# A change to a kernel

A Trainium2 kernel in Tile for eight cores. Each change is traced through the code before it is run; then its result is given, and at the end why.

## The reference

~~~python
import numpy as np
import jax
import jax.numpy as jnp
def _softmax(x, axis=-1):
    return jax.nn.softmax(x, axis=axis)
def _gelu(x):
    return jax.nn.gelu(x, approximate=True)
def _silu(x):
    return jax.nn.silu(x)
def _sigmoid(x):
    return jax.nn.sigmoid(x)
def _layernorm(x, axis=-1, eps=1e-05):
    m = jnp.mean(x, axis=axis, keepdims=True)
    v = jnp.var(x, axis=axis, keepdims=True)
    return (x - m) / jnp.sqrt(v + eps)
def _scatter_add(tgt, idx, src, axis=0):
    return tgt.at[idx].add(src)
def _segment_sum(src, seg, n):
    return jax.ops.segment_sum(src, seg, n)
kernel_name = 'mk_seq_postln_d1_jaxref_r8_422bff'
def setup_float32(seed: int=0):
    np.random.seed(seed)
    _w = jnp.asarray
    def _L0_attn_setup():
        import jax, jax.numpy as jnp
        import numpy as np
        B, T, C, R = (8, 128, 128, 64)
        EPS = 1e-05
        key = jax.random.key(0)
        ks = jax.random.split(key, 8)
        x = jax.random.normal(ks[0], (B, T, C), dtype=jnp.float32)
        W_attn = jax.random.normal(ks[1], (3 * C, C), dtype=jnp.float32) * 0.02
        W_proj = jax.random.normal(ks[2], (C, C), dtype=jnp.float32) * 0.02
        lora_attn_A = jax.random.normal(ks[3], (C, R), dtype=jnp.float32) * 0.02
        lora_attn_B = jax.random.normal(ks[4], (R, 3 * C), dtype=jnp.float32) * 0.02
        lora_proj_A = jax.random.normal(ks[5], (C, R), dtype=jnp.float32) * 0.02
        lora_proj_B = jax.random.normal(ks[6], (R, C), dtype=jnp.float32) * 0.02
        bn_gamma = jnp.ones((3 * C,), dtype=jnp.float32)
        bn_beta = jnp.zeros((3 * C,), dtype=jnp.float32)
        return {'x': x, 'W_attn': W_attn, 'W_proj': W_proj, 'lora_attn_A': lora_attn_A, 'lora_attn_B': lora_attn_B, 'lora_proj_A': lora_proj_A, 'lora_proj_B': lora_proj_B, 'bn_gamma': bn_gamma, 'bn_beta': bn_beta}
    _L0_attn_in = _L0_attn_setup()
    def _L0_ffn_setup():
        import jax, jax.numpy as jnp
        import numpy as np
        B, L, D = (4, 256, 128)
        E, K, S = (8, 2, 2)
        F = 176
        SCALE = 1.0
        INIT = 0.02
        def _swiglu(x, wg, wu, wd):
            return jax.nn.silu(x @ wg) * (x @ wu) @ wd
        key = jax.random.key(0)
        ks = jax.random.split(key, 8)
        return {'hidden_states': jax.random.normal(ks[0], (B, L, D), jnp.float32), 'gate_w': jax.random.normal(ks[1], (D, E), jnp.float32) * INIT, 'exp_gate': jax.random.normal(ks[2], (E, D, F), jnp.float32) * INIT, 'exp_up': jax.random.normal(ks[3], (E, D, F), jnp.float32) * INIT, 'exp_down': jax.random.normal(ks[4], (E, F, D), jnp.float32) * INIT, 'sh_gate': jax.random.normal(ks[5], (S, D, F), jnp.float32) * INIT, 'sh_up': jax.random.normal(ks[6], (S, D, F), jnp.float32) * INIT, 'sh_down': jax.random.normal(ks[7], (S, F, D), jnp.float32) * INIT}
    _L0_ffn_in = _L0_ffn_setup()
    _d = {'L0_attn_x': _L0_attn_in['x'], 'L0_attn_W_attn': _L0_attn_in['W_attn'], 'L0_attn_W_proj': _L0_attn_in['W_proj'], 'L0_attn_lora_attn_A': _L0_attn_in['lora_attn_A'], 'L0_attn_lora_attn_B': _L0_attn_in['lora_attn_B'], 'L0_attn_lora_proj_A': _L0_attn_in['lora_proj_A'], 'L0_attn_lora_proj_B': _L0_attn_in['lora_proj_B'], 'L0_attn_bn_gamma': _L0_attn_in['bn_gamma'], 'L0_attn_bn_beta': _L0_attn_in['bn_beta'], 'L0_ffn_gate_w': _L0_ffn_in['gate_w'], 'L0_ffn_exp_gate': _L0_ffn_in['exp_gate'], 'L0_ffn_exp_up': _L0_ffn_in['exp_up'], 'L0_ffn_exp_down': _L0_ffn_in['exp_down'], 'L0_ffn_sh_gate': _L0_ffn_in['sh_gate'], 'L0_ffn_sh_up': _L0_ffn_in['sh_up'], 'L0_ffn_sh_down': _L0_ffn_in['sh_down']}
    _x0 = _d['L0_attn_x']
    _d['L0_attn_x'] = jax.random.normal(jax.random.fold_in(jax.random.key(0), 1), (4, 512, 128), dtype=_x0.dtype)
    del _x0
    return _d
def reference_float32(L0_attn_x, L0_attn_W_attn, L0_attn_W_proj, L0_attn_lora_attn_A, L0_attn_lora_attn_B, L0_attn_lora_proj_A, L0_attn_lora_proj_B, L0_attn_bn_gamma, L0_attn_bn_beta, L0_ffn_gate_w, L0_ffn_exp_gate, L0_ffn_exp_up, L0_ffn_exp_down, L0_ffn_sh_gate, L0_ffn_sh_up, L0_ffn_sh_down):
    def _L0_attn_ref(x, W_attn, W_proj, lora_attn_A, lora_attn_B, lora_proj_A, lora_proj_B, bn_gamma, bn_beta):
        import jax, jax.numpy as jnp
        import numpy as np
        B, T, C, R = (8, 128, 128, 64)
        EPS = 1e-05
        Bb, Tt, Cc = x.shape
        Wm_attn = W_attn + (lora_attn_A @ lora_attn_B).reshape(W_attn.shape)
        xa = jnp.einsum('btc,dc->btd', x, Wm_attn)
        mean = xa.mean(axis=(0, 1))
        var = xa.var(axis=(0, 1))
        xa = (xa - mean) * jax.lax.rsqrt(var + EPS) * bn_gamma + bn_beta
        q, k, v = jnp.split(xa, 3, axis=-1)
        scale = 1.0 / jnp.sqrt(jnp.asarray(Cc, dtype=x.dtype))
        att = jnp.einsum('btc,bsc->bts', q, k) * scale
        causal = jnp.tril(jnp.ones((Tt, Tt), dtype=bool))
        att = jnp.where(causal[None, :, :], att, -jnp.inf)
        att = jax.nn.softmax(att, axis=-1)
        y = jnp.einsum('bts,bsc->btc', att, v)
        y = jnp.einsum('btc,dc->btd', y, W_proj)
        Wm_proj = W_proj + (lora_proj_A @ lora_proj_B).reshape(W_proj.shape)
        y = jnp.einsum('btc,dc->btd', y, Wm_proj)
        return y
    def _L0_ffn_ref(hidden_states, gate_w, exp_gate, exp_up, exp_down, sh_gate, sh_up, sh_down):
        import jax, jax.numpy as jnp
        import numpy as np
        B, L, D = (4, 256, 128)
        E, K, S = (8, 2, 2)
        F = 176
        SCALE = 1.0
        INIT = 0.02
        def _swiglu(x, wg, wu, wd):
            return jax.nn.silu(x @ wg) * (x @ wu) @ wd
        Bx, Lx, Dx = hidden_states.shape
        x = hidden_states.reshape(-1, Dx)
        T = x.shape[0]
        shared = jnp.zeros_like(x)
        for i in range(sh_gate.shape[0]):
            shared = shared + _swiglu(x, sh_gate[i], sh_up[i], sh_down[i])
        logits = x @ gate_w
        probs = jax.nn.softmax(logits.astype(jnp.float32), axis=-1)
        w, sel = jax.lax.top_k(probs, K)
        w = w / jnp.sum(w, axis=-1, keepdims=True)
        w = w.astype(hidden_states.dtype)
        Wte = jnp.zeros((T, exp_gate.shape[0]), hidden_states.dtype)
        Wte = Wte.at[jnp.arange(T)[:, None], sel].add(w)
        routed = jnp.zeros_like(x)
        for e in range(exp_gate.shape[0]):
            routed = routed + Wte[:, e:e + 1] * _swiglu(x, exp_gate[e], exp_up[e], exp_down[e])
        out = shared + SCALE * routed
        return out.reshape(Bx, Lx, Dx)
    x = L0_attn_x
    x = _layernorm(x + _L0_attn_ref(x, L0_attn_W_attn, L0_attn_W_proj, L0_attn_lora_attn_A, L0_attn_lora_attn_B, L0_attn_lora_proj_A, L0_attn_lora_proj_B, L0_attn_bn_gamma, L0_attn_bn_beta), axis=-1)
    x = _layernorm(x + _L0_ffn_ref(x, L0_ffn_gate_w, L0_ffn_exp_gate, L0_ffn_exp_up, L0_ffn_exp_down, L0_ffn_sh_gate, L0_ffn_sh_up, L0_ffn_sh_down), axis=-1)
    return x
_drawn_inputs = setup_float32
def setup_float32(seed=0):
    import zlib
    import numpy as np
    out = dict(_drawn_inputs(seed))
    spreads = {'L0_attn_bn_gamma': (1.0, 0.6), 'L0_attn_bn_beta': (0.0, 0.8)}
    factors = {'L0_attn_W_attn': 5.357,
     'L0_attn_W_proj': 4.666,
     'L0_attn_lora_attn_A': 8.0,
     'L0_attn_lora_attn_B': 8.0,
     'L0_attn_lora_proj_A': 8.0,
     'L0_attn_lora_proj_B': 8.0,
     'L0_ffn_gate_w': 8.0,
     'L0_ffn_exp_gate': 8.0,
     'L0_ffn_exp_up': 8.0,
     'L0_ffn_exp_down': 8.0,
     'L0_ffn_sh_gate': 5.932,
     'L0_ffn_sh_up': 5.907,
     'L0_ffn_sh_down': 5.878}
    for name, (base, spread) in spreads.items():
        noise = np.random.default_rng([zlib.crc32(name.encode()), seed]).standard_normal(out[name].shape)
        drawn = base * np.exp(spread * noise) if base else spread * noise
        out[name] = jnp.asarray(drawn.astype(out[name].dtype))
    for name, factor in factors.items():
        out[name] = (out[name] * factor).astype(out[name].dtype)
    return out
def setup_inputs():
    return {k: jnp.asarray(v).astype(jnp.bfloat16) for k, v in setup_float32(0).items()}
def reference(**inputs):
    out = reference_float32(**{k: v.astype(jnp.float32) for k, v in inputs.items()})
    return jax.tree.map(lambda v: v.astype(jnp.bfloat16), out)
~~~

## The kernel

This version passes the check below.

~~~python
from contextlib import ExitStack
import ml_dtypes
import numpy as np
import concourse.bass as bass
from concourse import mybir
from concourse.libnrt import (
    PhysicalAddress,
    get_dma_mask_from_physical,
    logical_to_physical_core_id,
)
F32 = mybir.dt.float32
F32R = mybir.dt.float32r
BF16 = mybir.dt.bfloat16
ALU = mybir.AluOpType
ACTF = mybir.ActivationFunctionType
AX = mybir.AxisListType
POOL = mybir.EngineType.Pool
NEG = -1.0e30
EPS = 1e-5
def input_shard_spec():
    return {}
def kernel(tc, ins, outs):
    nc = tc.nc
    P = 128
    N_TOK = 2048
    E = P + 8
    x = ins["L0_attn_x"]
    out = outs[0]
    sc = 1.0 / float(np.sqrt(128.0))
    tri = np.arange(P)
    strict = np.where(tri[None, :] < tri[:, None], 0.0, NEG)
    incl = np.where(tri[None, :] <= tri[:, None], 0.0, NEG)
    mask_tab = nc.inline_tensor(np.stack([strict, incl]).astype(ml_dtypes.bfloat16), name="mask_tab")
    with ExitStack() as ctx:
        cp = ctx.enter_context(tc.tile_pool(name="const", bufs=1))
        wk = ctx.enter_context(tc.tile_pool(name="work", bufs=2))
        ps = ctx.enter_context(tc.tile_pool(name="ps", bufs=8, space=bass.MemoryType.PSUM))
        ctx.enter_context(tc.manual_schedule())
        def psum(shape, dtype=F32):
            return ps.tile(shape, dtype, tag="ps", name="ps")
        def sb(shape, dtype, name):
            return cp.tile(shape, dtype, name=name)
        mm = nc.tensor.matmul
        xs = sb([P, 8, 258], BF16, "xs")
        nc.vector.memset(xs[:, :, 0:1], 1.0)
        nc.vector.memset(xs[:, :, 257:258], 1.0)
        dummy = sb([P, 2], F32, "dummy")
        nc.vector.memset(dummy[:], 0.0)
        nc.scalar.preload_act_table_set("natural_log_exp_and_others")
        warm = sb([P, 512], BF16, "warm")
        nc.vector.memset(warm[:], 0.0)
        A1 = sb([P, 64], BF16, "A1")
        B1 = sb([64, 384], BF16, "B1")
        W3 = sb([P, 3, P], BF16, "W3")
        xv = x[:, :, :].flatten().rearrange("(p n c) -> p n c", p=P, n=8)
        nc.gpsimd.dma_start(out=B1[:], in_=ins["L0_attn_lora_attn_B"][:, :])
        nc.sync.dma_start(out=A1[:], in_=ins["L0_attn_lora_attn_A"][:, :])
        nc.sync.dma_start(out=W3[:], in_=ins["L0_attn_W_attn"][:, :].rearrange("(i t) c -> i t c", t=3))
        for m in range(0, 8, 2):
            nc.sync.dma_start(out=xs[:, m:m + 2, 1:257], in_=xv[:, m:m + 2, :])
        pid_a = nc.scalar.partition_id()
        bq = pid_a // 2
        hq = pid_a % 2
        xk = sb([P, 2, 2, P], BF16, "xk")
        xb = x[:, :, :].rearrange("b (h p j) c -> b h p j c", h=2, j=2)
        own = xb[bass.ds(bq, 1), :, :, bass.ds(hq, 1), :].rearrange("b h p j c -> p (b h j) c")
        oth = xb[bass.ds(bq, 1), :, :, bass.ds(1 - hq, 1), :].rearrange("b h p j c -> p (b h j) c")
        hold = sb([P, 1], BF16, "hold")
        nc.scalar.copy(hold[:], A1[:, 0:1])
        nc.scalar.dma_start(out=xk[:, :, 0, :], in_=own)
        nc.scalar.dma_start(out=xk[:, :, 1, :], in_=oth)
        mask = sb([P, 4, P], BF16, "mask")
        nc.scalar.dma_start(
            out=mask[:, 3, :], in_=mask_tab[bass.ds(hq, 1), :, :].rearrange("o p s -> p (o s)")
        )
        ident = sb([P, P], BF16, "ident")
        nc.gpsimd.memset(ident[:], 1.0)
        nc.gpsimd.affine_select(
            out=ident[:], in_=ident[:], compare_op=ALU.is_equal, fill=0.0, base=0, pattern=[[-1, P]],
            channel_multiplier=1,
        )
        A2 = sb([P, 64], BF16, "A2")
        B2 = sb([64, P], BF16, "B2")
        Wp = sb([P, P], BF16, "Wp")
        gbr = sb([6, P], BF16, "gbr")
        gw = sb([P, 8], BF16, "gw")
        nc.sync.dma_start(out=gbr[0:3, :], in_=ins["L0_attn_bn_gamma"][:].rearrange("(b j) -> b j", j=P))
        nc.sync.dma_start(out=gbr[3:6, :], in_=ins["L0_attn_bn_beta"][:].rearrange("(b j) -> b j", j=P))
        nc.gpsimd.dma_start(out=gw[:], in_=ins["L0_ffn_gate_w"][:, :])
        nc.gpsimd.dma_start(out=A2[:], in_=ins["L0_attn_lora_proj_A"][:, :])
        nc.gpsimd.dma_start(out=B2[:], in_=ins["L0_attn_lora_proj_B"][:, :])
        nc.gpsimd.dma_start(out=Wp[:], in_=ins["L0_attn_W_proj"][:, :])
        wg = sb([P, 1408 + 384], BF16, "wg")
        wu = sb([P, 1408 + 384], BF16, "wu")
        wd = sb([P, 14, P], BF16, "wd")
        pid_s = nc.sync.partition_id()
        mhalf = sb([P, 2], F32, "mhalf")
        nc.vector.memset(mhalf[:], -0.5)
        epst = sb([P, 1], F32, "epst")
        nc.vector.memset(epst[:], EPS)
        identf = sb([P, P], F32, "identf")
        nc.vector.memset(mask[:, 0:3, :], 0.0)
        nc.vector.memset(wg[:, 1760:1792], 0.0)
        nc.vector.memset(wu[:, 1760:1792], 0.0)
        nc.vector.memset(wd[96:128, 13, :], 0.0)
        nc.vector.tensor_copy(identf[:], ident[:])
        identr = sb([P, P], F32R, "identr")
        nc.vector.tensor_copy(identr[:], ident[:])
        cent = sb([P, E], BF16, "cent")
        nc.vector.tensor_scalar(cent[:, 0:P], ident[:], -1.0 / P, None, ALU.add)
        nc.gpsimd.affine_select(
            out=mask[:, 2, :], in_=mask[:, 2, :], compare_op=ALU.is_ge, fill=NEG, base=0, pattern=[[-1, P]],
            channel_multiplier=1,
        )
        warm_ps = psum([P, 512])
        def keep_warm(n, cols=512):
            for _ in range(n):
                mm(warm_ps[:, 0:cols], lhsT=warm[:, 0:P], rhs=warm[:, 0:cols], start=True, stop=True)
        keep_warm(3)
        keep_warm(1, 256)
        near = [sb([P, 3, 2, P], BF16, f"near{h}") for h in range(2)]
        far = [sb([P, 2, P], BF16, f"far{h}") for h in range(2)]
        cc = ctx.enter_context(
            tc.collective(
                replica_groups=[list(range(8))], shared_outs=[t[:] for t in near + far], sems=4
            )
        )
        m2_ps = psum([P, 130])
        mm(m2_ps[:], lhsT=warm[:, 0:P], rhs=warm[:, 0:130], start=True, stop=False)
        at_ps = psum([64, P], BF16)
        nc.tensor.transpose(at_ps[:], A1[:], ident[:])
        AT = sb([64, P], BF16, "AT")
        nc.vector.tensor_copy(AT[:], at_ps[:])
        wt_ps = psum([P, 384])
        wt3 = wt_ps[:].rearrange("c (i t) -> c t i", t=3)
        for s in range(3):
            mm(wt3[:, s, :], lhsT=W3[:, s, :], rhs=ident[:], start=(s == 0), stop=False)
        for s in range(3):
            mm(wt3[:, s, :], lhsT=B1[:, s * P:(s + 1) * P], rhs=AT[:], start=False, stop=(s == 2))
        WT = sb([P, 384], F32, "WT")
        nc.vector.tensor_copy(WT[:], wt_ps[:])
        WTh = sb([P, 256], BF16, "WTh")
        nc.scalar.copy(WTh[:], WT[:, 0:256])
        WTl = sb([P, 256], BF16, "WTl")
        nc.vector.tensor_sub(WTl[:], WT[:, 0:256], WTh[:])
        gb_ps = psum([P, 6], BF16)
        gb = sb([P, 2, 3], F32, "gb")
        cst = sb([P, 2], F32, "cst")
        gks = sb([P, 1], F32, "gks")
        for m in range(8):
            mm(m2_ps[:, 0:129], lhsT=xs[:, m, 1:129], rhs=xs[:, m, 0:129], start=False, stop=False)
            mm(m2_ps[:, 1:130], lhsT=xs[:, m, 129:257], rhs=xs[:, m, 129:258], start=False, stop=(m == 7))
        m2 = sb([P, 130], F32, "m2")
        nc.vector.tensor_scalar(m2[:], m2_ps[:], 1.0 / N_TOK, None, ALU.mult)
        wm_ps = psum([P, 3, P])
        for b in range(3):
            nc.tensor.transpose(wm_ps[:, b, :], WT[:, b * P:(b + 1) * P], identf[:])
        cg_ps = psum([P, 8])
        mm(cg_ps[:], lhsT=cent[:, 0:P], rhs=gw[:], start=True, stop=True)
        Wqk = sb([P, 2, P], F32, "Wqk")
        nc.scalar.copy(Wqk[:], wm_ps[:, 0:2, :])
        Wv = sb([P, P], F32, "Wv")
        Wm = [Wqk[:, 0, :], Wqk[:, 1, :], Wv[:]]
        xt_ps = psum([P, 4, P], BF16)
        for h in range(2):
            for o in range(2):
                nc.tensor.transpose(xt_ps[:, 2 * h + o, :], xk[:, h, o, :], ident[:])
        cg = sb([P, 8], F32, "cg")
        A2f = sb([P, 64], F32, "A2f")
        nc.gpsimd.tensor_copy(A2f[:], A2[:])
        nc.vector.tensor_copy(cg[:], cg_ps[:])
        st_ps = [psum([P, 130]) for _ in range(3)]
        for b in range(2):
            mm(st_ps[b][:], lhsT=WT[:, b * P:(b + 1) * P], rhs=m2[:], start=True, stop=True)
        a2_ps = psum([64, E])
        mm(a2_ps[:, 0:P], lhsT=A2[:], rhs=cent[:, 0:P], start=True, stop=True)
        mm(a2_ps[:, P:E], lhsT=A2f[:], rhs=cg[:], start=True, stop=True)
        nc.tensor.transpose(gb_ps[:], gbr[:], ident[0:6, 0:6])
        mm(st_ps[2][:], lhsT=WT[:, 2 * P:3 * P], rhs=m2[:], start=True, stop=True)
        xkT = sb([P, 2, 2, P], BF16, "xkT")
        nc.scalar.copy(xkT[:].rearrange("c h o p -> c (h o) p"), xt_ps[:])
        nc.scalar.copy(Wv[:], wm_ps[:, 2, :])
        A2T = sb([64, E], F32, "A2T")
        B2f = sb([64, P], F32, "B2f")
        pace = sb([P, 1], BF16, "pace")
        nc.scalar.copy(A2T[:], a2_ps[:])
        nc.gpsimd.tensor_copy(pace[:], xk[:, 1, 1, 0:1])
        Wpf = sb([P, P], F32, "Wpf")
        nc.gpsimd.tensor_copy(Wpf[:], Wp[:])
        nc.gpsimd.tensor_copy(B2f[:], B2[:])
        nc.gpsimd.tensor_copy(wg[:, 1408:1409], pace[:])
        cgh = cent[:, P:E]
        cgl = sb([P, 8], BF16, "cgl")
        nc.gpsimd.tensor_copy(cgh, cg[:])
        nc.gpsimd.tensor_sub(cgl[:], cg[:], cgh)
        for w, shn in ((wg, "L0_ffn_sh_gate"), (wu, "L0_ffn_sh_up")):
            nc.sync.dma_start(
                out=w[:, 1408:1760].rearrange("c (s f) -> c s f", s=2),
                in_=ins[shn][:, :, :].rearrange("s c f -> c s f"),
            )
        for w, exn in ((wg, "L0_ffn_exp_gate"), (wu, "L0_ffn_exp_up")):
            nc.sync.dma_start(
                out=w[:, 0:1408].rearrange("c (e f) -> c e f", e=8),
                in_=ins[exn][:, :, :].rearrange("e c f -> c e f"),
            )
        shd = ins["L0_ffn_sh_down"][:, :, :].rearrange("s f d -> (s f) d")
        nc.sync.dma_start(out=wd[:, 11:13, :], in_=shd[0:256, :].rearrange("(k p) d -> p k d", p=P))
        nc.sync.dma_start(out=wd[0:96, 13, :], in_=shd[256:352, :])
        nc.sync.dma_start(
            out=wd[:, 0:11, :],
            in_=ins["L0_ffn_exp_down"][:, :, :].flatten().rearrange("(p k d) -> p k d", p=P, k=11),
        )
        q_ps = psum([P, 2, P])
        mm(q_ps[:], lhsT=WTh[:, 0:P], rhs=xkT[:, :, 0, :], start=True, stop=False)
        mm(q_ps[:], lhsT=WTl[:, 0:P], rhs=xkT[:, :, 0, :], start=False, stop=True)
        k_ps = [psum([P, 2, P]) for _ in range(2)]
        def keys(h):
            mm(k_ps[h][:], lhsT=WTh[:, P:2 * P], rhs=xkT[:, h, :, :], start=True, stop=False)
            mm(k_ps[h][:], lhsT=WTl[:, P:2 * P], rhs=xkT[:, h, :, :], start=False, stop=True)
        wpt_ps = psum([P, E])
        mm(wpt_ps[:, 0:P], lhsT=Wp[:], rhs=cent[:, 0:P], start=True, stop=False)
        mm(wpt_ps[:, P:E], lhsT=Wpf[:], rhs=cg[:], start=False, stop=False)
        mm(wpt_ps[:], lhsT=B2f[:], rhs=A2T[:], start=False, stop=True)
        keys(0)
        keys(1)
        nmean = sb([P, 3], F32, "nmean")
        msq = sb([P, 3], F32, "msq")
        ex2 = sb([P, 3], F32, "ex2")
        var = sb([P, 3], F32, "var")
        rst = sb([P, 3], F32, "rst")
        junk = [sb([P, P], F32, f"junk{b}") for b in range(3)]
        def second(b):
            nc.vector.tensor_tensor_reduce(
                out=junk[b][:], in0=st_ps[b][:, 1:129], in1=Wm[b], scale=1.0, scalar=EPS, op0=ALU.mult,
                op1=ALU.add, accum_out=ex2[:, b:b + 1],
            )
        def first(b):
            nc.vector.tensor_reduce(
                out=nmean[:, b:b + 1], in_=st_ps[b][:, 0:130:129], axis=AX.X, op=ALU.add, negate=True
            )
        def variance(b):
            nc.vector.tensor_scalar(
                var[:, b:b + 1], ex2[:, b:b + 1], msq[:, b:b + 1], EPS, ALU.subtract, ALU.max
            )
        second(0)
        first(0)
        first(1)
        second(1)
        nc.vector.tensor_mul(msq[:, 0:2], nmean[:, 0:2], nmean[:, 0:2])
        nc.vector.tensor_copy(gb[:].rearrange("p a b -> p (a b)"), gb_ps[:])
        variance(0)
        variance(1)
        nc.vector.tensor_scalar(gks[:], gb[:, 0, 1:2], sc, None, ALU.mult)
        first(2)
        second(2)
        nc.vector.tensor_mul(msq[:, 2:3], nmean[:, 2:3], nmean[:, 2:3])
        nc.vector.tensor_mul(cst[:, 0:1], gks[:], gb[:, 0, 0:1])
        nc.vector.tensor_mul(cst[:, 1:2], gks[:], gb[:, 1, 0:1])
        variance(2)
        qc = sb([P, 2, P], F32, "qc")
        lnv = sb([P, 2], F32, "lnv")
        nc.scalar.activation(lnv[:], var[:, 0:2], ACTF.Ln)
        nc.scalar.activation(qc[:, 0, :], q_ps[:, 0, :], ACTF.Identity, bias=nmean[:, 0:1], scale=1.0)
        nc.scalar.activation(rst[:, 0:2], lnv[:], ACTF.Exp, scale=-0.5)
        c10 = sb([P, 2], F32, "c10")
        nc.gpsimd.tensor_tensor(rst[:, 2:3], var[:, 2:3], mhalf[:, 0:1], ALU.pow)
        WpT = sb([P, E], F32, "WpT")
        nc.scalar.copy(WpT[:], wpt_ps[:])
        kT = sb([P, 2, 2 * P], F32, "kT")
        nc.scalar.copy(kT[:, 0, :], k_ps[0][:].rearrange("c o p -> c (o p)"))
        nc.scalar.activation(qc[:, 1, :], q_ps[:, 1, :], ACTF.Identity, bias=nmean[:, 0:1], scale=1.0)
        nc.scalar.copy(kT[:, 1, :], k_ps[1][:].rearrange("c o p -> c (o p)"))
        s0_ps = psum([P, 2, P])
        s1_ps = psum([P, 4, P])
        mm(s0_ps[:], lhsT=ident[:], rhs=mask[:, 2:4, :], start=True, stop=False)
        nc.vector.scalar_tensor_tensor(
            out=c10[:, 0:1], in0=rst[:, 0:1], scalar=rst[:, 1:2], in1=cst[:, 0:1], op0=ALU.mult, op1=ALU.mult
        )
        nc.vector.tensor_mul(c10[:, 1:2], rst[:, 1:2], cst[:, 1:2])
        qs = [sb([P, P], F32, "qs0"), sb([P, P], F32, "qs1")]
        nc.vector.tensor_scalar(qs[0][:], qc[:, 0, :], c10[:, 0:1], c10[:, 1:2], ALU.mult, ALU.add)
        nc.scalar.activation(qs[1][:], qc[:, 1, :], ACTF.Identity, bias=c10[:, 1:2], scale=c10[:, 0:1])
        MT = sb([P, E], F32, "MT")
        mt_ps = psum([P, E])
        mm(mt_ps[:], lhsT=Wpf[:], rhs=WpT[:], start=True, stop=True)
        mm(s1_ps[:], lhsT=ident[:], rhs=mask[:], start=True, stop=False)
        av = sb([P, 2], F32, "av")
        aMT = sb([P, E], F32, "aMT")
        bbc = sb([P, P], F32, "bbc")
        nc.vector.scalar_tensor_tensor(
            out=aMT[:], in0=mt_ps[:], scalar=rst[:, 2:3], in1=gb[:, 0, 2:3].to_broadcast([P, E]), op0=ALU.mult,
            op1=ALU.mult,
        )
        nc.vector.tensor_mul(av[:, 0:1], rst[:, 2:3], gb[:, 0, 2:3])
        nc.scalar.copy(MT[:], mt_ps[:])
        nc.vector.scalar_tensor_tensor(
            out=av[:, 1:2], in0=nmean[:, 2:3], scalar=av[:, 0:1], in1=gb[:, 1, 2:3], op0=ALU.mult, op1=ALU.add
        )
        mm(s0_ps[:], lhsT=qs[0][:], rhs=kT[:, 0, :], start=False, stop=True)
        g_ps = psum([P, E])
        mm(g_ps[:], lhsT=Wv[:], rhs=aMT[:], start=True, stop=True)
        mm(s1_ps[:], lhsT=qs[1][:], rhs=kT[:], start=False, stop=True)
        Gh = sb([P, E], BF16, "Gh")
        Gl = sb([P, E], BF16, "Gl")
        xG = sb([P, 4, E], F32, "xG")
        xres = sb([P, 2, E], F32, "xres")
        nmax = [sb([P, 1], F32, f"nmax{h}") for h in range(2)]
        p_sb = [sb([P, 2 * h + 2, P], F32R, f"p{h}") for h in range(2)]
        lsum = [sb([P, 1], F32, f"lsum{h}") for h in range(2)]
        rl = [sb([P, 1], F32, f"rl{h}") for h in range(2)]
        pT = [sb([P, 2, P], F32, "pT0"), sb([P, 4, P], F32, "pT1")]
        z1 = [sb([P, E], F32, "z10"), sb([P, E], F32, "z11")]
        def flat(t):
            return t[:].rearrange("t a s -> t (a s)")
        def peak(h, s_ps):
            nc.vector.reduce_max(nmax[h][:], flat(s_ps), axis=AX.X, negate=True)
        def soften(h, s_ps):
            nc.scalar.activation(
                p_sb[h][:], s_ps[:], ACTF.Exp, bias=nmax[h][:], scale=1.0, accum_out=lsum[h][:]
            )
        def flip(h, i, copy):
            for a in range(2):
                nc.tensor.transpose(pt_ps[h + i][:, a, :], p_sb[h][:, 2 * i + a, :], identr[:])
            copy(pT[h][:, 2 * i:2 * i + 2, :], pt_ps[h + i][:])
        def mix(h, o_ps, blocks):
            for a in blocks:
                mm(o_ps[:], lhsT=pT[h][:, a, :], rhs=xG[:, a, :], start=(a == 0), stop=(a == 2 * h + 1))
        def residual(h, o_ps):
            nc.vector.scalar_tensor_tensor(
                out=z1[h][:], in0=o_ps[:], scalar=rl[h][:], in1=xres[:, h, :], op0=ALU.mult, op1=ALU.add
            )
        peak(0, s0_ps)
        nc.vector.tensor_copy(bbc[:], av[:, 1:2].to_broadcast([P, P]))
        nc.scalar.copy(Gh[:], g_ps[:])
        soften(0, s0_ps)
        nc.vector.tensor_sub(Gl[:], g_ps[:], Gh[:])
        peak(1, s1_ps)
        pt_ps = [psum([P, 2, P], F32R) for _ in range(3)]
        flip(0, 0, nc.scalar.copy)
        xg_ps = [psum([P, 2, E]) for _ in range(2)]
        for i in range(2):
            for o in range(2):
                for part, g in enumerate((Gh, Gl)):
                    mm(xg_ps[i][:, o, :], lhsT=xkT[:, i, o, :], rhs=g[:], start=(part == 0), stop=(part == 1))
        nc.scalar.copy(xG[:, 0:2, :], xg_ps[0][:])
        nc.vector.tensor_copy(xG[:, 2:4, :], xg_ps[1][:])
        r_ps = [psum([P, E]), None]
        def centred(h):
            mm(r_ps[h][:], lhsT=xkT[:, h, 0, :], rhs=cent[:], start=True, stop=False)
            mm(r_ps[h][:, P:E], lhsT=xkT[:, h, 0, :], rhs=cgl[:], start=False, stop=False)
            mm(r_ps[h][:], lhsT=bbc[:], rhs=MT[:], start=False, stop=True)
        centred(0)
        soften(1, s1_ps)
        o0_ps = psum([P, E])
        mix(0, o0_ps, range(2))
        nc.vector.reciprocal(rl[0][:], lsum[0][:])
        nc.vector.tensor_copy(xres[:, 0, :], r_ps[0][:])
        residual(0, o0_ps)
        flip(1, 0, nc.scalar.copy)
        x1 = [sb([P, P], F32, f"x1{h}") for h in range(2)]
        x1T = [sb([P, P], BF16, f"x1T{h}") for h in range(2)]
        nm = [sb([P, 1], F32, f"nm{h}") for h in range(2)]
        sq = [sb([P, P], F32, f"sq{h}") for h in range(2)]
        ve = [sb([P, 1], F32, f"ve{h}") for h in range(2)]
        rs = [sb([P, 1], F32, f"rs{h}") for h in range(2)]
        m8 = [sb([P, 8], F32, f"m8{h}") for h in range(2)]
        nmr = [sb([P, 1], F32, f"nmr{h}") for h in range(2)]
        th = [sb([P, 8], F32, f"th{h}") for h in range(2)]
        sel = [sb([P, 8], F32, f"sel{h}") for h in range(2)]
        wx = [sb([P, 8, 16], BF16, f"wx{h}") for h in range(2)]
        def power(h):
            nc.vector.tensor_tensor_reduce(
                out=sq[h][:], in0=z1[h][:, 0:P], in1=z1[h][:, 0:P], scale=1.0 / P, scalar=EPS, op0=ALU.mult,
                op1=ALU.add, accum_out=ve[h][:],
            )
        def rsqrt(h):
            nc.gpsimd.tensor_tensor(rs[h][:], ve[h][:], mhalf[:, 0:1], ALU.pow)
        def turn(src):
            t_ps = psum([P, P])
            nc.tensor.transpose(t_ps[:], src[:], identf[:])
            return t_ps
        def normal(h):
            nc.vector.tensor_scalar(x1[h][:], z1[h][:, 0:P], rs[h][:], None, ALU.mult)
        groups = [(11, 3), (0, 4), (4, 3), (7, 3), (10, 1)]
        def project(w, h, gi):
            c0, n = groups[gi]
            dst = psum([P, n, P])
            for k in range(n):
                ch = c0 + k
                if ch < 11:
                    lhsT = w[:, 0:1408].rearrange("c (p k) -> c k p", k=11)[:, ch, :]
                else:
                    lhsT = w[:, 1408 + (ch - 11) * P:1408 + (ch - 10) * P]
                mm(dst[:, k, :], lhsT=lhsT, rhs=x1T[h][:], start=True, stop=True)
            return dst
        def act(h, gi, g_ps):
            n = groups[gi][1]
            sg = wk.tile([P, 4, P], BF16, name="sg", bufs=8)
            nc.scalar.activation(sg[:, 0:n, :], g_ps[:], ACTF.Silu)
            return sg
        def weigh(eng, h, gi, sg, wb):
            c0, n = groups[gi]
            if c0 == 11:
                return sg
            sw = wk.tile([P, 4, P], BF16, name="sw", bufs=8)
            eng.tensor_mul(sw[:, 0:n, :], sg[:, 0:n, :], wb[:].unsqueeze(1).to_broadcast([P, n, P]))
            return sw
        def lift(h, gi, u_ps):
            c0, n = groups[gi]
            us = wk.tile([P, 4, P], BF16, name="us", bufs=8)
            nc.scalar.copy(us[:, 0:n, :], u_ps[:])
            return us
        def gated(h, gi, sw, u):
            n = groups[gi][1]
            hh = wk.tile([P, 4, P], BF16, name="hh", bufs=8)
            nc.vector.tensor_mul(hh[:, 0:n, :], sw[:, 0:n, :], u[:, 0:n, :])
            return hh
        def down(h, gi, hh, y_ps, last):
            c0, n = groups[gi]
            for k in range(n):
                mm(
                    y_ps, lhsT=hh[:, k, :], rhs=wd[:, c0 + k, :], start=False,
                    stop=(last and k == n - 1),
                )
        def send():
            for arm in tc.SwitchCoreId([POOL], n=128):
                r = arm.logical % 8
                base = arm.logical - r
                dst_phys = logical_to_physical_core_id(base, arm.node_id_4)
                if r:
                    pa = PhysicalAddress.from_phys(dst_phys, node_id=arm.node_id_4)
                    for h in range(2):
                        slot = far[h][:, r - 6, :] if r >= 6 else near[h][:, r // 2, r % 2, :]
                        cc.remote_dma(
                            slot, near[h][:, 0, 0, :], remote_sem=cc.sems[2 * h + (r >= 6)],
                            pid=pa.pnc, routing_id=pa.rid,
                            dma_engine_mask=get_dma_mask_from_physical(arm.pa.phys, dst_phys),
                        )
                else:
                    cc.wait_entry_barrier(synchronizes=[])
                    def lanes(ranks):
                        return sum(
                            get_dma_mask_from_physical(
                                logical_to_physical_core_id(base + rr, arm.node_id_4), dst_phys
                            ).bit_count()
                            for rr in ranks
                        )
                    for h in range(2):
                        cc.wait_inc(cc.sems[2 * h], lanes(range(1, 6)), acquire=[near[h][:]])
                        cc.wait_inc(cc.sems[2 * h + 1], lanes(range(6, 8)), acquire=[far[h][:]])
        y2_ps = [psum([P, 256]), psum([P, 256])]
        lgs = [z1[h][:, P:E] for h in range(2)]
        wbs = [y2_ps[h][:, 128:256] for h in range(2)]
        def top2(h):
            nc.vector.max(m8[h][:], lgs[h])
        def midpoint(h):
            nc.gpsimd.tensor_scalar(nm[h][:], m8[h][:, 0:1], m8[h][:, 1:2], -0.5, ALU.add, ALU.mult)
        def shifted(h):
            nc.gpsimd.tensor_mul(nmr[h][:], nm[h][:], rs[h][:])
        def squash(h):
            nc.scalar.activation(th[h][:], lgs[h], ACTF.Tanh, bias=nmr[h][:], scale=rs[h][:])
        def chosen(h):
            nc.vector.tensor_scalar(sel[h][:], lgs[h], m8[h][:, 1:2], 0.5, ALU.is_ge, ALU.mult)
        def weights(h):
            nc.vector.scalar_tensor_tensor(
                out=wx[h][:], in0=th[h][:].unsqueeze(2).to_broadcast([P, 8, 16]), scalar=1.0,
                in1=sel[h][:].unsqueeze(2).to_broadcast([P, 8, 16]), op0=ALU.add, op1=ALU.mult,
            )
        def spread(h):
            mm(wbs[h], lhsT=wx[h][:].rearrange("t e r -> t (e r)"), rhs=ident[:], start=True, stop=True)
        wb = [sb([P, P], BF16, f"wb{h}") for h in range(2)]
        gt, up, sg, us, sw, hh, flipped = {}, {}, {}, {}, {}, {}, {}
        def gate(*i):
            gt[i] = project(wg, *i)
        def rise(*i):
            up[i] = project(wu, *i)
        def silu(*i):
            sg[i] = act(*i, gt[i])
        def carry(*i):
            us[i] = lift(*i, up[i])
        def spin(*i, eng=nc.vector):
            sw[i] = weigh(eng, *i, sg[i], wb[i[0]])
        def join(*i):
            hh[i] = gated(*i, sw.get(i, sg[i]), us.get(i, up[i]))
        def fall(*i, last=False):
            down(*i, hh[i], y2_ps[i[0]][:, 0:P], last)
        def seed(h):
            mm(y2_ps[h][:, 0:P], lhsT=x1T[h][:], rhs=ident[:], start=True, stop=False)
        lst = [sb([P, 6], F32, f"lst{h}") for h in range(2)]
        lmv = [sb([P, 2], F32, f"lmv{h}") for h in range(2)]
        lrs = [sb([P, 1], F32, f"lrs{h}") for h in range(2)]
        def sums(h):
            nc.vector.bn_stats(lst[h][:], y2_ps[h][:, 0:P])
        def moments(h):
            nc.vector.bn_aggr(lmv[h][:], lst[h][:])
        def preload():
            nc.scalar.activation(dummy[:, 1:2], dummy[:, 1:2], ACTF.Sqrt)
        def root(h):
            nc.scalar.activation(lsd[h][:], lmv[h][:, 1:2], ACTF.Sqrt, bias=epst[:], scale=1.0)
        def invert(h):
            nc.vector.reciprocal(lrs[h][:], lsd[h][:])
        lsd = [sb([P, 1], F32, f"lsd{h}") for h in range(2)]
        yc = [sb([P, P], F32, f"yc{h}") for h in range(2)]
        def drop(h, eng):
            if eng is nc.scalar:
                eng.activation(yc[h][:], y2_ps[h][:, 0:P], ACTF.Identity, bias=lmv[h][:, 0:1], scale=-1.0)
            else:
                eng.tensor_scalar(yc[h][:], y2_ps[h][:, 0:P], lmv[h][:, 0:1], -1.0, ALU.subtract, ALU.mult)
        def finish(h):
            nc.vector.tensor_scalar(near[h][:, 0, 0, :], yc[h][:], lrs[h][:], -1.0, ALU.mult, ALU.mult)
        nc.scalar.activation(dummy[:, 1:2], dummy[:, 1:2], ACTF.Silu)
        power(0)
        rsqrt(0)
        flip(1, 1, nc.vector.tensor_copy)
        r_ps[1] = psum([P, E])
        centred(1)
        nc.vector.tensor_copy(xres[:, 1, :], r_ps[1][:])
        nc.vector.reciprocal(rl[1][:], lsum[1][:])
        top2(0)
        midpoint(0)
        shifted(0)
        o1_ps = psum([P, E])
        mix(1, o1_ps, range(4))
        normal(0)
        flipped["x", 0] = turn(x1[0])
        chosen(0)
        residual(1, o1_ps)
        nc.scalar.copy(x1T[0][:], flipped["x", 0][:])
        power(1)
        gate(0, 4)
        rsqrt(1)
        gate(0, 0)
        top2(1)
        midpoint(1)
        squash(0)
        silu(0, 4)
        gate(0, 1)
        rise(0, 0)
        weights(0)
        silu(0, 0)
        spread(0)
        chosen(1)
        silu(0, 1)
        normal(1)
        shifted(1)
        gate(0, 3)
        nc.vector.tensor_copy(wb[0][:], wbs[0])
        gate(0, 2)
        rise(0, 3)
        flipped["x", 1] = turn(x1[1])
        rise(0, 4)
        spin(0, 4, eng=nc.gpsimd)
        silu(0, 3)
        join(0, 0)
        nc.vector.tensor_copy(x1T[1][:], flipped["x", 1][:])
        spin(0, 1, eng=nc.gpsimd)
        squash(1)
        join(0, 4)
        spin(0, 3)
        rise(0, 2)
        gate(1, 3)
        weights(1)
        silu(0, 2)
        rise(0, 1)
        gate(1, 2)
        spread(1)
        carry(0, 2)
        seed(0)
        gate(1, 1)
        join(0, 3)
        silu(1, 3)
        fall(0, 0)
        nc.scalar.copy(wb[1][:], wbs[1])
        join(0, 1)
        spin(0, 2, eng=nc.gpsimd)
        silu(1, 2)
        silu(1, 1)
        rise(1, 3)
        gate(1, 0)
        silu(1, 0)
        spin(1, 3)
        join(0, 2)
        fall(0, 4)
        rise(1, 1)
        gate(1, 4)
        rise(1, 0)
        rise(1, 2)
        spin(1, 2, eng=nc.gpsimd)
        join(1, 3)
        fall(0, 1)
        join(1, 0)
        silu(1, 4)
        seed(1)
        carry(1, 1)
        spin(1, 1, eng=nc.gpsimd)
        fall(0, 3)
        join(1, 2)
        fall(0, 2, last=True)
        fall(1, 3)
        sums(0)
        spin(1, 4, eng=nc.gpsimd)
        join(1, 1)
        rise(1, 4)
        fall(1, 2)
        preload()
        fall(1, 0)
        moments(0)
        root(0)
        fall(1, 1)
        join(1, 4)
        fall(1, 4, last=True)
        invert(0)
        drop(0, nc.scalar)
        sums(1)
        finish(0)
        moments(1)
        root(1)
        drop(1, nc.vector)
        invert(1)
        finish(1)
        send()
        ov = out[:, :, :].rearrange("b (h p j) c -> h p b (j c)", h=2, j=2)
        for h in range(2):
            nc.sync.dma_start(
                out=ov[h][:, 0:3, :], in_=near[h][:].rearrange("p b j c -> p b (j c)"), cond=(pid_s == 0)
            )
            nc.scalar.dma_start(
                out=ov[h][:, 3, :], in_=far[h][:].rearrange("p j c -> p (j c)"), cond=(pid_a == 0)
            )
~~~

## The check

Each version is built for the chip and then run in the instruction-level simulator with its race detector on. The run must end, and the outputs must be finite and agree with the reference within bounds. A version can fail by a data race, a semaphore race, a deadlock, NaN or inf, wrong values, a read of memory that it has not written, or a refusal by the build. The simulator fills memory that was never written with NaN and refuses most reads of bytes that still belong to an earlier tile. Tile gives a tile its slot at its first write; tiles of one tag take their slots in the order in which the code first writes them, while other ready work may be reordered; a deadlock over slots is found when the kernel is built.

## Change 1, to the kernel above

~~~diff
--- before.py
+++ after.py
@@ -381,7 +381,7 @@
             return t_ps
         def normal(h):
             nc.vector.tensor_scalar(x1[h][:], z1[h][:, 0:P], rs[h][:], None, ALU.mult)
-        groups = [(11, 3), (0, 4), (4, 3), (7, 3), (10, 1)]
+        groups = [(11, 3), (0, 4), (4, 4), (8, 3)]
         def project(w, h, gi):
             c0, n = groups[gi]
             dst = psum([P, n, P])
@@ -524,98 +524,86 @@
         normal(0)
         flipped["x", 0] = turn(x1[0])
         chosen(0)
+        nc.scalar.copy(x1T[0][:], flipped["x", 0][:])
         residual(1, o1_ps)
-        nc.scalar.copy(x1T[0][:], flipped["x", 0][:])
+        squash(0)
         power(1)
-        gate(0, 4)
         rsqrt(1)
+        top2(1)
+        weights(0)
+        midpoint(1)
         gate(0, 0)
-        top2(1)
-        midpoint(1)
-        squash(0)
-        silu(0, 4)
+        chosen(1)
+        normal(1)
         gate(0, 1)
         rise(0, 0)
-        weights(0)
+        spread(0)
+        gate(0, 3)
         silu(0, 0)
-        spread(0)
-        chosen(1)
+        shifted(1)
+        gate(0, 2)
         silu(0, 1)
-        normal(1)
-        shifted(1)
-        gate(0, 3)
         nc.vector.tensor_copy(wb[0][:], wbs[0])
-        gate(0, 2)
+        join(0, 0)
+        flipped["x", 1] = turn(x1[1])
+        rise(0, 1)
         rise(0, 3)
-        flipped["x", 1] = turn(x1[1])
-        rise(0, 4)
-        spin(0, 4, eng=nc.gpsimd)
         silu(0, 3)
-        join(0, 0)
+        squash(1)
+        silu(0, 2)
         nc.vector.tensor_copy(x1T[1][:], flipped["x", 1][:])
         spin(0, 1, eng=nc.gpsimd)
-        squash(1)
-        join(0, 4)
+        gate(1, 2)
+        gate(1, 3)
         spin(0, 3)
-        rise(0, 2)
-        gate(1, 3)
         weights(1)
-        silu(0, 2)
-        rise(0, 1)
-        gate(1, 2)
         spread(1)
-        carry(0, 2)
-        seed(0)
+        join(0, 3)
+        gate(1, 0)
         gate(1, 1)
-        join(0, 3)
-        silu(1, 3)
-        fall(0, 0)
-        nc.scalar.copy(wb[1][:], wbs[1])
-        join(0, 1)
         spin(0, 2, eng=nc.gpsimd)
         silu(1, 2)
+        join(0, 1)
+        rise(0, 2)
+        rise(1, 2)
+        nc.scalar.copy(wb[1][:], wbs[1])
+        silu(1, 3)
+        spin(1, 2)
         silu(1, 1)
+        silu(1, 0)
+        spin(1, 3, eng=nc.gpsimd)
         rise(1, 3)
-        gate(1, 0)
-        silu(1, 0)
-        spin(1, 3)
         join(0, 2)
-        fall(0, 4)
         rise(1, 1)
-        gate(1, 4)
+        seed(0)
+        carry(1, 3)
+        fall(0, 3)
+        spin(1, 1, eng=nc.gpsimd)
+        seed(1)
+        join(1, 2)
         rise(1, 0)
-        rise(1, 2)
-        spin(1, 2, eng=nc.gpsimd)
         join(1, 3)
+        fall(0, 2)
         fall(0, 1)
+        fall(0, 0, last=True)
+        fall(1, 2)
+        fall(1, 3)
         join(1, 0)
-        silu(1, 4)
-        seed(1)
         carry(1, 1)
-        spin(1, 1, eng=nc.gpsimd)
-        fall(0, 3)
-        join(1, 2)
-        fall(0, 2, last=True)
-        fall(1, 3)
+        preload()
+        join(1, 1)
         sums(0)
-        spin(1, 4, eng=nc.gpsimd)
-        join(1, 1)
-        rise(1, 4)
-        fall(1, 2)
-        preload()
-        fall(1, 0)
         moments(0)
         root(0)
-        fall(1, 1)
-        join(1, 4)
-        fall(1, 4, last=True)
+        fall(1, 0)
+        drop(0, nc.scalar)
+        fall(1, 1, last=True)
+        sums(1)
         invert(0)
-        drop(0, nc.scalar)
-        sums(1)
-        finish(0)
         moments(1)
         root(1)
-        drop(1, nc.vector)
+        drop(1, nc.scalar)
+        finish(0)
         invert(1)
         finish(1)
         send()
~~~

### Trace

1. The diff, in order.
 - `groups` becomes `[(11, 3), (0, 4), (4, 4), (8, 3)]`. This sets the chunk ranges, the PSUM shapes `[P, n, P]` and the `sg`/`sw`/`us`/`hh` slices.
 - Lines after `chosen(0)`: `x1T[0]`, `residual(1)`, `squash(0)` and the router work for half 1 are reordered.
 - The gate, rise, silu, spin, join and fall calls are reordered. All index-4 calls go. `carry(0, 2)` goes, `carry(1, 3)` arrives, `carry(1, 1)` stays.
 - Engines change: `spin(1, 2)` to VectorE, `spin(1, 3)` to GpSimd.
 - `seed` and `fall` are reordered, with `last=True` moved to `fall(0, 0)` and `fall(1, 1)`.
 - Tail: `drop(1, nc.scalar)` replaces the VectorE form, and `finish(0)` moves behind it.

2. Chunk coverage. The groups give 11..13, 0..3, 4..7 and 8..10, so 14 chunks, each once. In `project`, `ch < 11` picks the expert view with k=11; the last is ch=10, inside it. Chunk 13 reads columns 1408+256 to 1408+384 = 1792, the width of `wg`. The largest destination is 4 × 128 × 4 = 2048 bytes, exactly one bank, which the Trainium skill's PSUM page sets as the limit of one matmul output; each matmul here writes 128 columns of it. `down` reads `wd[:, c0 + k, :]`, largest index 13 of 14. In bounds.

3. Is any index-4 call, or a call without its producer, left? The new list has:
 - gates 00, 01, 03, 02, 12, 13, 10, 11
 - rises 00, 01, 03, 02, 12, 13, 11, 10
 - silus 00, 01, 03, 02, 12, 13, 11, 10
 - spins 01, 03, 02, 12, 13, 11
 - joins 00, 03, 01, 02, 12, 13, 10, 11
 - falls 03, 02, 01, 00, 12, 13, 10, 11

 Eight of each, six spins (group 0 needs none). Every dictionary key is set before its use: `spin(0, 2)` follows `silu(0, 2)`, `join(1, 3)` follows `carry(1, 3)` and `spin(1, 3)`, and `join(1, 1)` follows `carry(1, 1)` and `spin(1, 1)`.

4. Router chain, half 0: `squash(0)` reads `nmr[0]` and `rs[0]`, written by `shifted(0)` and `rsqrt(0)` above the hunk. `weights(0)` comes after `squash(0)` and `chosen(0)`. `spread(0)` follows `weights(0)`, then the `wb[0]` copy, then `spin(0, 1)`. Half 1: `residual(1)` writes `z1[1]`; `power`, `rsqrt`, `top2`, `midpoint`, `chosen`, `normal`, `shifted`, `squash`, `weights`, `spread`, the `wb[1]` copy and then `spin(1, 2)`. Each producer precedes its reader in the code, so Tile records the dependency and supplies the wait. `gate(1, 2)`, the first reader of `x1T[1]`, stands after the copy from `flipped["x", 1]`, whose `turn` follows `normal(1)`. No stale or unwritten source.

5. Do eight PSUM slots suffice? Count live tiles in code order. After the `x1T[0]` copy and `residual(1)`, no earlier tile has a later access: 0.
 - gate00 1, gate01 2, rise00 3, spread0 (the `y2_ps[0]` tile) 4, gate03 5, silu00 4, gate02 5, silu01 4, join00 3.
 - turn 4, rise01 5, rise03 6, silu03 5, silu02 4, `x1T[1]` copy 3.
 - gate12 4, gate13 5, spread1 6, join03 5, gate10 6, gate11 7: these are y2_0, y2_1, u01, g12, g13, g10, g11.
 - silu12 6, join01 5, rise02 6, rise12 7, silu13 6, silu11 5, silu10 4.
 - rise13 5, join02 4, rise11 5, carry13 4, join12 3, rise10 4, then falling.

 The peak is 7 of 8. Every release needed by a first write lies earlier in the code, so the waits for slots all point backwards and cannot form a cycle. Could strict rotation bind instead? `y2_ps[0]` outlives more than eight later tiles in the passing version too, which strict rotation would not build.

6. Work pool. Each tag has 8 buffers: `sg` 8 tiles, `sw` 6, `us` 2, `hh` 8. None exceeds its slots, so no reuse happens at all. Tile shapes are unchanged at `[P, 4, P]`, and a group of 3 writes and reads only `0:n`, so the unwritten fourth slice is never read.

7. Accumulation in `y2_ps`. `spread(h)` opens and closes columns 128:256; the `wb[h]` copy reads them; then `seed(h)` with `start=True` writes 0:128. The PSUM page says a `first_mm` clears bits over the whole bank but not data. Does a later start hit an open sum? For half 0: spread0, wb0, seed0, fall 03, 02, 01, 00 with stop. For half 1: spread1, wb1, seed1, fall 12, 13, 10, 11 with stop. Only one start follows the spread in each bank, and none comes between a seed and its last fall. The two halves are different tiles, hence different banks. Sums are complete.

8. Readers after the stop: `sums(0)` stands after `fall(0, 0, last=True)`, and `sums(1)` after `fall(1, 1, last=True)`. ScalarE `drop(0)` and VectorE `sums(0)` read one bank; the page warns that colliding reads raise an error too, but `drop(0)` takes `lmv[0]` from `moments(0)`, which takes `lst[0]` from `sums(0)`. So they are ordered by data. The same chain orders half 1, whose `drop` is now on ScalarE.

9. Engine legality. The GpSimd spins read `sg` and `wb`, both SBUF, and write SBUF `sw`; no PSUM operand. `join` reads one PSUM input at most (`up`), the other is SBUF. `carry` on ScalarE may read PSUM. `drop(1, nc.scalar)` computes `-y + mean` with an SBUF bias; `finish` multiplies by `lrs` and -1, giving (y - mean) × lrs. The sign is kept.

10. Activation tables. `preload()` follows the last Silu (`silu(1, 0)`) and the last `carry`. After it come only Sqrt and Identity. The ScalarE page says the back end places a load before an activation that needs one, so an earlier Tanh does not change values.

11. Tail. `finish(0)` follows `drop(0)` and `invert(0)`; `invert(0)` follows `root(0)`. `finish(1)` follows `drop(1)` and `invert(1)`. `send()` and its semaphore counts are untouched, and both `near[h][:, 0, 0, :]` writes still precede it.

12. Weighing. The riskiest access is the first write of gate11, when seven tiles are live; `join(0, 3)` just before has released u03, and one slot remains spare. The second is the `seed` start beside `wbs`, closed by the `wb[h]` copies ahead of the seeds. No fault is found, so the forecast is that the check is passed; what remains is unseen behaviour of the scheduler around the reordered queues.

Verdict before the run: it passes the check (chance of passing: 91 in 100).

### Result

The version passed the check.

## Why change 1 passed

A near version gave wrong values:

~~~text
AssertionError: relative error 2.972075e-01 > 2e-2
assert 0.2972075244292608 < 0.02
~~~

From that version to this one:

~~~diff
--- before.py
+++ after.py
@@ -382,5 +382,5 @@
         def normal(h):
             nc.vector.tensor_scalar(x1[h][:], z1[h][:, 0:P], rs[h][:], None, ALU.mult)
-        groups = [(11, 3), (0, 4), (4, 3), (7, 3), (10, 1)]
+        groups = [(11, 3), (0, 4), (4, 4), (8, 3)]
         def project(w, h, gi):
             c0, n = groups[gi]
~~~

The most breakable place is the pairing of `groups` with the calls that index it. The calls no longer use index 4, so four entries must cover all 14 chunks. `groups = [(11, 3), (0, 4), (4, 4), (8, 3)]` does so: 11 to 13, 0 to 3, 4 to 7 and 8 to 10, each once. Eight `fall` calls, indices 0 to 3 for both halves, sum them, and `last=True` stands on each half's final one.

The near version kept `(4, 3), (7, 3), (10, 1)` under the same calls. Indices 0 to 3 then cover 0 to 9 and 11 to 13. Entry 4, `(10, 1)`, is called by nothing, so chunk 10 of the routed experts is never projected and `wd[:, 10, :]` is never added, in either half. Every accumulation still ends with a stop; the sum is merely short. Its message, `relative error 2.972075e-01 > 2e-2`, fits that: finite and wrong. The `groups` line is the only line that differs.

The rule comes from the code: `fall` adds only the chunks in `groups[gi]`. The wider `(4, 4)` tile is 4 × 128 × 4 = 2048 bytes, one bank in the Trainium skill's PSUM page. No chip run is shown: not run.

The trace in hindsight. The forecast was right. Step 2 decided it: it counted 14 chunks, each once, and step 3 completed it by finding all four indices called for both halves with no index 4 left. Step 5's PSUM count recounts to the same peak, 7 of 8. Step 5's remark on strict rotation and step 12's "unseen behaviour of the scheduler" lean on how the builder behaves; the pass settles, for the build and the simulator, that the new order finds its slots without a cycle.

To carry over. When a table of chunk groups is regrouped while the calls that index it are rewritten, list the chunks reached through the indices actually called and check that each occurs exactly once; an entry left uncalled drops its term without any error except the numbers.
